# A change to a kernel

A Trainium2 kernel in raw Bass. Each change is traced through the code before it is run; then its result is given, and at the end why.

## The inputs

From the reference program:

~~~python
kernel_name = 'mk_perceiver_d4_seqx_r2_40ef1f'
~~~

The reference program's inputs, by name, type and shape:

~~~text
x: float32 [8, 64, 512]
ctx_1024: float32 [8, 512, 512]
mask_BxSxS2_ff0: float32 [8, 64, 512]
L0_xattn_Wq: float32 [512, 512]
L0_xattn_bq: float32 [512]
L0_xattn_Wk: float32 [512, 512]
L0_xattn_bk: float32 [512]
L0_xattn_Wv: float32 [512, 512]
L0_xattn_bv: float32 [512]
L0_xattn_Wo: float32 [512, 512]
L0_xattn_bo: float32 [512]
L0_attn_w_qkv: float32 [1536, 512]
L0_attn_w_proj: float32 [512, 512]
L0_ffn_ln_scale: float32 [512]
L0_ffn_ln_bias: float32 [512]
L0_ffn_gate_w: float32 [8, 512]
L0_ffn_Wg: float32 [8, 512, 1024]
L0_ffn_Wu: float32 [8, 512, 1024]
L0_ffn_Wd: float32 [8, 1024, 512]
L0_ffn_sWg: float32 [512, 1024]
L0_ffn_sWu: float32 [512, 1024]
L0_ffn_sWd: float32 [1024, 512]
L1_xattn_Wq: float32 [512, 512]
L1_xattn_Wk: float32 [512, 512]
L1_xattn_Wv: float32 [512, 512]
L1_xattn_Wo: float32 [512, 512]
L1_xattn_pre_g: float32 [512]
L1_xattn_pre_b: float32 [512]
L1_xattn_ln_g: float32 [512]
L1_xattn_ln_b: float32 [512]
L1_attn_in_proj_W: float32 [4096, 512]
L1_attn_in_proj_b: float32 [4096]
L1_attn_conv_w: float32 [1024, 4]
L1_attn_conv_b: float32 [1024]
L1_attn_dyn_W: float32 [96, 1024]
L1_attn_dyn_b: float32 [96]
L1_attn_dt_c: float32 [32]
L1_attn_selB_W: float32 [64, 1024]
L1_attn_selC_W: float32 [64, 1024]
L1_attn_seldt_W: float32 [32, 1024]
L1_attn_beta_W: float32 [32, 1024]
L1_attn_beta_b: float32 [32]
L1_attn_rg_W: float32 [32, 1024]
L1_attn_rg_b: float32 [32]
L1_attn_ug_W: float32 [32, 1024]
L1_attn_ug_b: float32 [32]
L1_attn_Q_W: float32 [2048, 1024]
L1_attn_out_W: float32 [512, 1024]
L1_attn_D: float32 [1024]
L1_attn_rms_w: float32 [512]
L1_attn_gn_w: float32 [1024]
L1_attn_gn_b: float32 [1024]
L1_ffn_gate_W: float32 [512, 4]
L1_ffn_gate_b: float32 [4]
L1_ffn_W1: float32 [4, 512, 512]
L1_ffn_b1: float32 [4, 512]
L1_ffn_g1: float32 [4, 512]
L1_ffn_be1: float32 [4, 512]
L1_ffn_W2: float32 [4, 512, 512]
L1_ffn_b2: float32 [4, 512]
L1_ffn_g2: float32 [4, 512]
L1_ffn_be2: float32 [4, 512]
L2_xattn_Wq: float32 [512, 512]
L2_xattn_bq: float32 [512]
L2_xattn_Wk: float32 [512, 512]
L2_xattn_bk: float32 [512]
L2_xattn_Wv: float32 [512, 512]
L2_xattn_bv: float32 [512]
L2_attn_ln1_g: float32 [2, 512]
L2_attn_ln1_b: float32 [2, 512]
L2_attn_wq: float32 [2, 512, 512]
L2_attn_bq: float32 [2, 512]
L2_attn_wk: float32 [2, 512, 512]
L2_attn_bk: float32 [2, 512]
L2_attn_wv: float32 [2, 512, 512]
L2_attn_bv: float32 [2, 512]
L2_attn_wo: float32 [2, 512, 512]
L2_attn_bo: float32 [2, 512]
L2_attn_ln2_g: float32 [2, 512]
L2_attn_ln2_b: float32 [2, 512]
L2_attn_w1: float32 [2, 512, 2048]
L2_attn_b1: float32 [2, 2048]
L2_attn_w2: float32 [2, 2048, 512]
L2_attn_b2: float32 [2, 512]
L2_attn_lnf_g: float32 [512]
L2_attn_lnf_b: float32 [512]
L2_ffn_Wg: float32 [512, 8]
L2_ffn_W1: float32 [8, 512, 2048]
L2_ffn_W2: float32 [8, 2048, 512]
L3_xattn_Wq: float32 [512, 512]
L3_xattn_bq: float32 [512]
L3_xattn_Wk: float32 [512, 512]
L3_xattn_bk: float32 [512]
L3_xattn_Wv: float32 [512, 512]
L3_xattn_bv: float32 [512]
L3_xattn_Wo: float32 [512, 512]
L3_xattn_bo: float32 [512]
L3_attn_Wq: float32 [512, 512]
L3_attn_bq: float32 [512]
L3_attn_Wk: float32 [512, 512]
L3_attn_bk: float32 [512]
L3_attn_Wv: float32 [512, 512]
L3_attn_bv: float32 [512]
L3_attn_Wo: float32 [512, 512]
L3_attn_bo: float32 [512]
L3_attn_W1: float32 [512, 2048]
L3_attn_b1: float32 [2048]
L3_attn_W2: float32 [2048, 512]
L3_attn_b2: float32 [512]
L3_attn_g1: float32 [512]
L3_attn_beta1: float32 [512]
L3_attn_g2: float32 [512]
L3_attn_beta2: float32 [512]
L3_ffn_gate_w: float32 [32, 512]
L3_ffn_gate_b: float32 [32]
L3_ffn_w1: float32 [32, 513, 2048]
L3_ffn_w2: float32 [32, 2049, 512]
~~~

## The kernel

This version passes the check below. Parts that the changes do not touch are left out, as marked.

~~~python
from contextlib import ExitStack, contextmanager
import numpy as np
import concourse.bass as bass
from concourse import mybir
F32 = mybir.dt.float32
ACT = mybir.ActivationFunctionType
ALU = mybir.AluOpType
X = mybir.AxisListType.X
P = 128
B, S, D = 8, 64, 512
N = B * S
T = N // P
C = D // P
SK = 512
KC = SK // P
class Signal:
    times = 1
    def __init__(self, sem):
        self.sem, self.made, self.base = sem, 0, 0
    def up(self, n=1):
        self.made += n * Signal.times
        return self.sem, n
    def at(self, n):
        return self.sem, self.base + n
@contextmanager
def repeat(eng, n):
    with eng.Fori(0, n) as i:
        Signal.times = n
        yield i
        Signal.times = 1
class Chain:
    def __init__(self, eng, steps, i=0, per=0):
        self.eng, self.steps, self.i, self.per = eng, steps, i, per
        self.start = steps.made
        self.n = 0
    def __call__(self, ins):
        ins.then_inc(*self.steps.up())
        self.n += 1
        self.eng.wait_ge(self.steps.sem, self.start + self.n + (self.i * self.per if self.per else 0))
    def end(self):
        assert not self.per or self.n == self.per, (self.n, self.per)
class Machine:
    def __init__(self, nc, ctx, d):
        self.nc, self.ctx, self.d = nc, ctx, d
        self.marks, self.idle = {}, []
        self.count = 0
        self.x = self.sb("x_tokens", [P, T, D])
        self.y = self.sb("normed_tokens", [P, T, D])
        self.yT = self.sb("normed_features", [P, C, N])
        self.ident = self.sb("identity", [P, P])
        self.ones = self.sb("ones_row", [1, P])
        self.minus_half = self.sb("minus_half", [P, T])
        self.stats = self.sb("stats", [P, T, 6])
        self.mv = self.sb("mean_var", [P, T, 2])
        self.den = self.sb("var_eps", [P, T])
        self.rstd = self.sb("rstd", [P, T])
        self.ps = ctx.enter_context(nc.psum_tensor("banks", [P, 8, 512], F32))
    def sb(self, name, shape):
        return self.ctx.enter_context(self.nc.sbuf_tensor(name, shape, F32))
    @contextmanager
    def local(self, **shapes):
        with ExitStack() as s:
            self.count += 1
            yield [s.enter_context(self.nc.sbuf_tensor(f"{n}_{self.count}", sh, F32)) for n, sh in shapes.items()]
    def sig(self, name):
        if name not in self.marks:
            if not self.idle:
                self.count += 1
                self.idle.append(Signal(self.ctx.enter_context(self.nc.semaphore(f"{name}_{self.count}"))))
# ... lines 70 to 75 stand in the diff
        self.marks = {}
    @contextmanager
    def block(self, *credits):
        for s in self.marks.values():
            s.base = s.made
        if credits:
            with self.nc.Block() as b:
                @b.gpsimd
                def _(pool):
                    for signal, n in credits:
                        pool.sem_inc(*signal.up(n))
        with self.nc.Block() as b:
            yield b
def constants(m):
    made, x_landed = m.sig("constants_made"), m.sig("x_landed")
    with m.block() as block:
        @block.gpsimd
        def _(pool):
            step = Chain(pool, made)
            step(pool.memset(m.ident[:], 0.0))
            step(pool.affine_select(out=m.ident[:], in_=m.ident[:], compare_op=ALU.not_equal, fill=1.0,
                                    base=0, pattern=[[-1, P]], channel_multiplier=1))
# ... lines 98 to 100 left out
        def _(sp):
            sp.dma_start(m.x[:], m.d["x"]).then_inc(*x_landed.up(16))
            sp.wait_ge(*x_landed.at(16))
def start_loads(sp, ahead):
    for signal, *pairs in (ahead if isinstance(ahead, list) else [ahead] if ahead else []):
        for dst, src in pairs:
            sp.dma_start(dst, src).then_inc(*signal.up(16))
# ... lines 108 to 112 left out
def normalise(m, dst, src, eps, rms=False, dstT=None, scale=None, bias=None, ahead=None, vectors=None):
    summed, ready, rooted = m.sig("moments_step"), m.sig("variance_ready"), m.sig("rstd_ready")
    normed, turned = m.sig("tile_normed"), m.sig("turned")
    with m.block() as block:
        send(block, ahead)
        landed = (vectors.sem, vectors.made) if vectors else None
        def take(eng, c):
            eng.wait_ge(*turned.at(c + 1))
            if eng is m.nc.scalar:
                m.nc.scalar.activation(dstT[:, c, :], m.ps[:, c, :], ACT.Identity,
                                       bias=0.0 if bias is None else bias[:, c:c + 1],
                                       scale=1.0 if scale is None else scale[:, c:c + 1])
# ... lines 125 to 132 left out
        def _(dve):
# ... lines 134 to 155 left out
            if dstT is not None:
                if landed:
                    dve.wait_ge(*landed)
# ... lines 159 to 164 left out
        if dstT is not None:
            @block.tensor
            def _(pe):
                for c in range(C):
# ... lines 169 to 172 left out
                    ins.then_inc(*turned.up())
            @block.scalar
            def _(act):
                if landed:
                    act.wait_ge(*landed)
                for c in range(0, C, 2):
                    take(act, c)
def linear_features(m, outs, kchunks=C, sent=None, ahead=None, beside=None):
    landed = [m.sig(f"weights_landed_{i}") for i in range(len(outs))]
# ... lines 182 to 184 left out
    with m.block() as block:
        first = (sent.sem, sent.made) if sent else landed[0].at(16)
        @block.sync
        def _(sp):
            for o, (_, w, buf, _, _, _) in enumerate(outs):
                if o or not sent:
                    sp.dma_start(buf[:], w).then_inc(*landed[o].up(16))
            start_loads(sp, ahead)
        @block.tensor
        def _(pe):
            for n, (o, mm) in enumerate(work):
                _, _, buf, srcT, _, _ = outs[o]
                if mm == 0:
                    pe.wait_ge(*(landed[o].at(16) if o else first))
# ... lines 199 to 206 left out
        def take(eng, mine, signal):
            for n, (o, mm) in enumerate(work):
                if on_act[n] != mine:
                    continue
                dstT, _, _, _, bias, f = outs[o]
                eng.wait_ge(*product.at(n + 1))
                if mine:
                    eng.activation(dstT[:, mm, :], m.ps[:, n % 4, :], f,
                                   bias=0.0 if bias is None else bias[:, mm:mm + 1]).then_inc(*signal.up())
# ... lines 216 to 230 left out
def linear_tokens(m, dst, srcT, w, buf, kchunks, brow=None, add=None, sent=None, ahead=None):
    landed, product = m.sig("weights_landed_0"), m.sig("tokens_product")
# ... lines 233 to 271 left out
def cross_attention(m, oT, qT, hd, scale, wkb, wvb, ctxT, kbias=None, vbias=None, mask=None, clip=None, knorm=None,
                    ahead=None):
# ... lines 274 to 276 left out
    R = 4
# ... lines 278 to 284 left out
    turned, turned_taken, attended, o_taken = s("probs_turned"), s("probs_turned_taken"), s("attended"), s("attended_taken")
# ... lines 286 to 289 left out
    with m.local(kT=[P, 2, C, SK], v=[P, 2, KC, D], q2=[P, 2, J, P],
                 pr=[P, R, SK], prT=[P, 2, KC, P], sc=[P, 2, SK], col=[P, 2, J, 4],
                 extra=[P, few, SK], extraT=[P, C if knorm else 1, SK]) as \
            (kT, v, q2, pr, prT, sc, col, extra, extraT), \
            m.block((o_taken, 1), (turned_taken, 2)) as block:
        ps = m.ps
# ... lines 296 to 564 left out
def self_attention(m, oT, qT, kT, v, scale, clip=None, bound=None, custom=False, ahead=None):
    H, hd, R = 16, 32, 4
    s = m.sig
    scored, scores_taken, step_s = s("self_scored"), s("self_scores_taken"), s("self_step")
    centred, powered, inverted, zeroed = s("self_centred"), s("self_exp"), s("self_sum_inverted"), s("self_zeroed")
    probs_ready = s("self_probs_ready")
    turned, turned_taken = s("self_turned"), s("self_turned_taken")
    attended, o_taken = s("self_attended"), s("self_attended_taken")
    with m.local(sc=[P, 3, H, S], bd=[P, 2, H, P], prT=[P, 2, H, P], col=[P, 3, 3, H]) as (sc, bd, prT, col), \
            m.block() as block:
        ps = m.ps
# ... lines 576 to 580 left out
        def _(pe):
# ... lines 582 to 590 left out
            def turn_probs(t):
                pe.wait_ge(*probs_ready.at(t + 1))
                for g in range(R):
# ... lines 594 to 598 left out
                    ins.then_inc(*turned.up())
            def attend(t):
                pe.wait_ge(*turned_taken.at(R * t + R))
                if t >= 1:
                    pe.wait_ge(*o_taken.at(t))
# ... lines 604 to 619 left out
        def _(act):
            def take_scores(t):
# ... lines 622 to 624 left out
                for half in range(2):
                    rows = slice(64 * half, 64 * half + 64)
                    src = ps[rows, 0:R, :].rearrange("p r (c n) -> p r c n", c=R)[:, :, :, 64 * half:64 * half + 64]
                    act.activation(sc[rows, t % 3, :, :].rearrange("p (r c) n -> p r c n", r=R), src, ACT.Copy,
                                   scale=scale).then_inc(*scores_taken.up())
            def power(t):
                act.wait_ge(*centred.at(t + 1))
                act.activation(sc[:, t % 3, :, :], sc[:, t % 3, :, :], ACT.Exp).then_inc(*powered.up())
            def take_turned(t):
                for g in range(R):
                    act.wait_ge(*turned.at(R * t + g + 1))
                    if g == 0 and t >= 2:
                        act.wait_ge(*attended.at(t - 1))
                    act.activation(prT[:, t % 2, R * g:R * g + R, :].rearrange("p g n -> p (g n)"), ps[:, 4 + g % 2, :],
                                   ACT.Copy).then_inc(*turned_taken.up())
# ... lines 640 to 648 left out
        def _(dve):
            step = Chain(dve, step_s)
            def wide(a):
                return a.unsqueeze(2).to_broadcast([P, H, S])
            def rows_of(a):
                return a.unsqueeze(1).to_broadcast([P, H, S])
            def centre(t):
# ... lines 656 to 662 left out
                dve.tensor_tensor(w, w, wide(col[:, t % 3, 0, :]), ALU.subtract).then_inc(*centred.up())
            def finish(t):
                w = sc[:, t % 3, :, :]
                dve.wait_ge(*powered.at(t + 1))
# ... lines 667 to 669 left out
                if custom:
# ... lines 671 to 674 left out
                    dve.reciprocal(col[:, t % 3, 2, :], col[:, t % 3, 1, :]).then_inc(*inverted.up())
                else:
                    dve.reciprocal(col[:, t % 3, 2, :], col[:, t % 3, 1, :]).then_inc(*inverted.up())
                dve.wait_ge(*inverted.at(t + 1))
                if t >= 2:
                    dve.wait_ge(*turned.at(R * t - R))
# ... lines 681 to 691 left out
            def take_output(t):
                dve.wait_ge(*attended.at(t + 1))
                dve.tensor_copy(oT[:, :, t * P:(t + 1) * P],
                                ps[:, 6, :].rearrange("p (c n) -> p c n", c=C)).then_inc(*o_taken.up())
# ... lines 696 to 704 left out
def L0_xattn(m):
    d = m.d
    vectors, out_sent = m.sig("vectors_and_Wq"), m.sig("Wo_sent")
    with m.local(qT=[P, C, N], oT=[P, C, N], w=[P, C, D], bv=[P, D], bo=[P, D], b=[P, 2, C],
                 wkb=[P, C, D], wvb=[P, C, D], ctxT=[P, 2, C, SK]) as (qT, oT, w, bv, bo, b, wkb, wvb, ctxT):
# ... lines 710 to 717 left out
def L0_attn(m):
    d = m.d
    q_sent, v_sent, out_sent = m.sig("Wq_and_masks_sent"), m.sig("Wv_sent"), m.sig("Wo_sent")
    with m.local(qT=[P, C, N], kT=[P, C, N], v=[P, T, D], w=[P, C, D], w2=[P, C, D], w3=[P, C, D],
# ... lines 722 to 724 left out
                            (kT, d["L0_attn_w_k"], w2, m.yT, None, ACT.Identity)], sent=q_sent,
                        ahead=(v_sent, (w3[:], d["L0_attn_w_v"])))
        linear_tokens(m, v, m.yT, None, w3, C, sent=v_sent, ahead=(out_sent, (w[:], d["L0_attn_w_proj"])))
        self_attention(m, m.yT, qT, kT, v, 32 ** -0.5, 100.0, bound[:], custom=True)
        linear_tokens(m, m.x, m.yT, None, w, C, add=m.x, sent=out_sent)
def L3_xattn(m):
    d = m.d
    vectors, out_sent = m.sig("vectors_and_Wq"), m.sig("Wo_sent")
    with m.local(qT=[P, C, N], oT=[P, C, N], w=[P, C, D], bv=[P, D], bo=[P, D], b=[P, 2, C],
                 wkb=[P, C, D], wvb=[P, C, D], ctxT=[P, 2, C, SK]) as (qT, oT, w, bv, bo, b, wkb, wvb, ctxT):
        normalise(m, m.y, m.x, 1e-5, dstT=m.yT, ahead=(
            vectors, (w[:], d["L3_xattn_Wq"]), (b[:, 0, :], d["L3_xattn_bq"]), (b[:, 1, :], d["L3_xattn_bk"]),
            (bv[:], d["L3_xattn_bv"].partition_broadcast(P)), (bo[:], d["L3_xattn_bo"].partition_broadcast(P))))
        linear_features(m, [(qT, None, w, m.yT, b[:, 0, :], ACT.Identity)], sent=vectors,
                        ahead=first_loads(m, wkb, wvb, ctxT, d["L3_xattn_Wk"], d["L3_xattn_Wv"]))
# ... lines 740 to 746 stand in the diff
        @block.tensor
        def _(pe):
# ... lines 749 to 758 stand in the diff
    with m.local(sc=[P, T, E], one=[P, T], cmp=[P, T, E, E], eq=[P, T, E, E], sel=[P, T, E]) as \
            (sc, one, cmp, eq, sel), m.block() as block:
        @block.scalar
        def _(act):
            act.wait_ge(*centred.at(1))
            act.activation(sc[:], sc[:], ACT.Exp).then_inc(*powered.up())
        @block.vector
        def _(dve):
            step = Chain(dve, step_s)
            wide = lambda a: a.unsqueeze(2).to_broadcast([P, T, E])
            step(dve.tensor_copy(sc[:], m.ps[:, 0, 0:T * E].rearrange("p (t e) -> p t e", t=T)))
            step(dve.tensor_reduce(one[:], sc[:], X, ALU.max))
            dve.tensor_tensor(sc[:], sc[:], wide(one[:]), ALU.subtract).then_inc(*centred.up())
            dve.wait_ge(*powered.at(1))
            if normal:
                step(dve.tensor_reduce(one[:], sc[:], X, ALU.add))
                step(dve.reciprocal(one[:], one[:]))
                step(dve.tensor_tensor(sc[:], sc[:], wide(one[:]), ALU.mult))
            for t in range(T):
                mine = sc[:, t, :].unsqueeze(2).to_broadcast([P, E, E])
                other = sc[:, t, :].unsqueeze(1).to_broadcast([P, E, E])
                dve.tensor_tensor(cmp[:, t], other, mine, ALU.is_gt)
                step(dve.tensor_tensor(eq[:, t], other, mine, ALU.is_equal))
                step(dve.tensor_tensor(eq[:, t], eq[:, t], before, ALU.mult))
            step(dve.tensor_tensor(cmp[:], cmp[:], eq[:], ALU.add))
            step(dve.tensor_reduce(sel[:], cmp[:], X, ALU.add))
            step(dve.tensor_scalar(sel[:], sel[:], float(k), None, ALU.is_lt))
            step(dve.tensor_tensor(w[:, :, 0:E], sc[:], sel[:], ALU.mult))
            if renormal:
                step(dve.tensor_reduce(one[:], w[:, :, 0:E], X, ALU.add))
                step(dve.tensor_scalar(one[:], one[:], eps, None, ALU.add))
                step(dve.reciprocal(one[:], one[:]))
                step(dve.tensor_tensor(w[:, :, 0:E], w[:, :, 0:E], wide(one[:]), ALU.mult))
# ... lines 792 to 868 stand in the diff
    vectors, out_sent = m.sig("vectors_and_Wq"), m.sig("Wo_sent")
    with m.local(qT=[P, C, N], oT=[P, C, N], w=[P, C, D], pre=[P, 2, C], ln=[P, 2, C], rows=[P, 2, D],
                 wkb=[P, C, D], wvb=[P, C, D], ctxT=[P, 2, C, SK]) as (qT, oT, w, pre, ln, rows, wkb, wvb, ctxT):
        normalise(m, m.y, m.x, 1e-5, ahead=(
             vectors, (pre[:, 0, :], d["L1_xattn_pre_g"]), (pre[:, 1, :], d["L1_xattn_pre_b"]),
             (ln[:, 0, :], d["L1_xattn_ln_g"]), (ln[:, 1, :], d["L1_xattn_ln_b"]),
             (rows[:, 0, :], d["L1_xattn_ln_g_row"].partition_broadcast(P)),
             (rows[:, 1, :], d["L1_xattn_ln_b_row"].partition_broadcast(P)), (w[:], d["L1_xattn_Wq"])))
        normalise(m, m.y, m.y, 1e-5, dstT=m.yT, scale=pre[:, 0, :], bias=pre[:, 1, :], vectors=vectors)
        linear_features(m, [(qT, None, w, m.yT, None, ACT.Identity)], sent=vectors,
                        ahead=first_loads(m, wkb, wvb, ctxT, d["L1_xattn_Wk"], d["L1_xattn_Wv"]))
        cross_attention(m, oT, qT, 64, 1.0 / temp, wkb, wvb, ctxT,
                        clip=10000.0 * temp, knorm=(pre[:, 0, :], pre[:, 1, :]), ahead=(out_sent, (w[:], d["L1_xattn_Wo"])))
        turn_back(m, m.y, oT)
        normalise(m, m.y, m.y, 1e-5, dstT=m.yT, scale=ln[:, 0, :], bias=ln[:, 1, :])
        product, gelu_done, step_s = m.sig("tokens_product"), m.sig("gelu_done"), m.sig("gelu_step")
        with m.block() as block:
            @block.tensor
            def _(pe):
                pe.wait_ge(out_sent.sem, out_sent.made)
# ... lines 889 to 907 left out
def turn_back(m, dst, srcT):
    turned = m.sig("turned")
    with m.block() as block:
        @block.tensor
        def _(pe):
            for t in range(T):
                for c in range(C):
                    ins = pe.transpose(m.ps[:, t, c * P:(c + 1) * P], srcT[:, c, t * P:(t + 1) * P], m.ident[:])
                ins.then_inc(*turned.up())
        @block.vector
        def _(dve):
            for t in range(T):
                dve.wait_ge(*turned.at(t + 1))
                dve.tensor_copy(dst[:, t, :], m.ps[:, t, :])
def L1_ffn(m):
    d, E = m.d, 4
    s = m.sig
    vectors, first_sent = s("gate_vectors"), s("first_expert_sent")
    w1_landed, w2_landed = s("e1_landed"), s("e2_landed")
    first, second, var_ready, rooted = s("e_first"), s("e_second"), s("e_var"), s("e_rstd")
    hidden, normed, turned, relued, step_s = s("e_hidden_normed"), s("e_normed"), s("e_turned"), s("e_relu"), s("e_step")
    with m.local(w=[P, T, E], gw=[P, C, E], gb=[1, E], before=[P, E, E], w1=[P, C, D], w2=[P, C, D], h=[P, T, D],
# ... lines 930 to 940 left out
        with m.block((normed, 1)) as block:
# ... lines 942 to 955 left out
            def _(pe):
                def products(bank, srcT, weights, bias, signal):
                    for t in range(T):
# ... lines 959 to 961 left out
                        pe.matmul(ps[:, bank + t, :], m.ones[0:1, :], bias, start=False, stop=True)\
                          .then_inc(*signal.up())
                def turn_hidden(e):
                    pe.wait_ge(*hidden.at(e + 1))
                    for c in range(C):
                        for t in range(T):
                            ins = pe.transpose(ps[:, c, t * P:(t + 1) * P], h[:, t, c * P:(c + 1) * P], m.ident[:])
                        ins.then_inc(*turned.up())
                pe.wait_ge(first_sent.sem, first_sent.made)
# ... lines 971 to 985 left out
            def _(act):
                with repeat(act, E) as e:
                    for c in range(C):
                        act.wait_ge(*turned.at(C * e + c + 1))
                        act.activation(hT[:, c, :], ps[:, c, :], ACT.Relu, bias=be1[:, e, c:c + 1],
                                       scale=g1[:, e, c:c + 1]).then_inc(*relued.up())
# ... lines 992 to 1036 left out
def L2_xattn(m):
    d = m.d
    scale = (D / 16) ** 0.5
    s = m.sig
    ctxt_landed, ctx_landed = [s("pair_ctxT_landed0"), s("pair_ctxT_landed1")], [s("pair_ctx_landed0"), s("pair_ctx_landed1")]
    scored, max_ready, powered, scaled = s("pair_scored"), s("pair_max_ready"), s("pair_exp"), s("pair_scaled")
    turned, taken, attended, o_taken, step_s = s("pair_turned"), s("pair_turned_taken"), s("pair_attended"), s("pair_attended_taken"), s("pair_step")
    biased = s("pair_bias_scored")
    with m.local(qT=[P, C, N], q2T=[P, C, N], w=[P, C, D], w2=[P, C, D], b=[P, 2, C], bv=[P, D],
                 ctxT=[P, 2, 2, C, SK], ctx=[P, 2, 2, KC, D]) as (qT, q2T, w, w2, b, bv, ctxT, ctx):
# ... lines 1047 to 1049 left out
        vectors, k_sent = s("vectors_and_Wq"), s("Wk_sent")
# ... lines 1051 to 1057 left out
        with m.local(pr=[P, SK], prT=[P, KC, P], sc=[P, SK],
                     col=[P, T, 4], qb=[P, T]) as (pr, prT, sc, col, qb), m.block() as block:
# ... lines 1060 to 1135 left out
    with m.local(wa=[P, C, FF], wb=[P, FF // P, D], cols2=[P, 2, C], b1c=[P, FF // P], b2r=[P, D]) as \
            (wa, wb, cols2, b1c, b2r):
        with m.local(qT=[P, C, N], kT=[P, C, N], v=[P, T, D], wqo=[P, C, D], wkk=[P, C, D], cols=[P, 6, C],
                     bvr=[P, D], bor=[P, D], bound=[P, S], trig=[P, 2, S], perm=[P, P]) as \
# ... lines 1140 to 1156 left out
        with m.local(h=[P, FF // P, N]) as (h,):
# ... lines 1158 to 1161 left out
    turned, sin_s, cos_s = m.sig("pairs_turned"), m.sig("sin_multiplied"), m.sig("cos_multiplied")
    with m.local(tmp=[P, 2 * C, N]) as (tmp,), m.block() as block:
# ... lines 1164 to 1188 left out
    with m.local(n=[P, T, D]) as (n,):
# ... lines 1190 to 1194 left out
        with m.local(rows=[P, 2, D]) as (rows,):
# ... lines 1196 to 1210 left out
    with m.local(n=[P, T, D]) as (n,):
# ... lines 1212 to 1215 left out
    d, E, F, CAP = m.d, 8, 2048, S // 8
    SL = B * CAP
    s = m.sig
    vectors = s("switch_vectors")
    w1_landed = [[s(f"switch_w1_landed{odd}{i}") for i in range(4)] for odd in range(2)]
    w2_landed = [s(f"switch_w2_landed{i}") for i in range(4)]
    with m.local(xT=[P, C, E + 1, SL], cmbT=[P, E, N], wa=[P, 2, 4, C, 512], wb=[P, 4, 4, D]) as (xT, cmbT, wa, wb):
        with m.local(w=[P, T, E], gw=[P, C, E], before=[P, E, E], earlier=[P, P], place=[P, CAP], one=[P, T, E],
                     disp=[P, T, E, SL], hot=[P, T * E, CAP]) as (w, gw, before, earlier, place, one, disp, hot):
# ... lines 1225 to 1297 left out
        up_done, gelu_done, turned, mine_ready = s("switch_up"), s("switch_gelu"), s("switch_turned"), s("switch_mine_ready")
        taken = [s("switch_turned_taken_dve"), s("switch_turned_taken_act")]
        down_done, o_taken, combined, cleared = s("switch_down"), s("switch_o_taken"), s("switch_combined"), s("switch_cleared")
        HALF = 64
        with m.local(mine=[P, 2, C, SL], cm=[P, 2, N], hq=[P, 2, 512], hT=[P, 2, 512], o=[P, 2, D]) as \
# ... lines 1303 to 1394 left out
    d, E, F = m.d, 32, 2048
    FC = F // P
# ... lines 1397 to 1399 left out
    vectors = s("last_vectors")
    with m.local(kept=[E, B, S], mT=[P, C, E + 1, B], oT=[P, C, B, E], b1c=[P, E, FC], b2c=[P, E, C],
                 wa=[P, 2, Q, F], wb=[P, 2, Q, Q, D], fold=[P, B], gw=[P, C, E], gb=[E, 1]) as \
# ... lines 1403 to 1410 left out
        scored, centred, powered, step_s = s("gate_scored"), s("route_centred"), s("route_exp"), s("route_step")
        kept_ready, k_turned, kt_taken, merged, merged_taken = s("kept_ready"), s("kept_turned"), s("kept_turned_taken"), s("merged"), s("merged_taken")
        with m.local(sc=[E, B, S], left=[E, B, S], top=[E, B, 8], one=[E, B], keptT=[P, T, E]) as \
# ... lines 1414 to 1476 left out
        up_done, down_done, h_copied, h_turned = s("last_up"), s("last_down"), s("last_h_copied"), s("last_h_turned")
        biased, h_ready, parts_copied, summed, o_taken = s("last_biased"), s("last_h_ready"), s("last_parts_copied"), s("last_summed"), s("last_o_taken")
        mine_ready, zeroed = s("last_mine_ready"), s("last_zeroed")
        with m.local(hq=[P, 512], pre=[P, FC, B], h=[P, FC, B4], part=[P, D],
                     mine=[P, 2, C, B4]) as (hq, pre, h, part, mine):
# ... lines 1482 to 1560 left out
        with m.local(o=[E, B, D]) as (o,), m.block() as block:
# ... lines 1562 to 1589 left out
    with m.local(pairs=[P, 6, NC, N], va=[P, NC, N], u=[P, NC, N], W=[P, NC, 512], vecs=[P, 8, NC], convw=[P, NC, 4],
                 inb=[P, 4 * NC], rmsw=[P, C]) as (pairs, va, u, W, vecs, convw, inb, rmsw):
        key = pairs[:, 4:6]
        flat = lambda a: a.rearrange("p c n -> p (c n)")
        weights = [flat(a).rearrange("p (k n) -> p k n", k=C) for a in (W[:], pairs[:, 2], pairs[:, 3])]
        out_sent = s("out_weights_sent")
        vectors, k_sent, small_sent = s("vectors_and_V"), s("K0_sent"), s("small_sent")
# ... lines 1597 to 1612 left out
        with m.local(quantT=[P, 2, N], qw=[P, 2, NC, P], mean=[P, P]) as (quantT, qw, mean):
# ... lines 1614 to 1619 left out
        linear_tokens(m, m.x, va, None, W, NC, m.y, m.x, sent=out_sent)
def convolution(m, u, v, w, vecs):
    NC = 8
    done, step_s = m.sig("convolved"), m.sig("conv_step")
    def convolve(dve):
        step = Chain(dve, step_s)
# ... lines 1626 to 1641 left out
class SmallParts:
    def __init__(self, pairs, W):
        H, NC = 32, 8
        NS = 11 * H
        self.weights = W[:].rearrange("p c n -> p (c n)")[:, 0:NC * NS].rearrange("p (c n) -> p c n", c=NC)
# ... lines 1647 to 1834 left out
def L1_scan(m, pairs, q, u, qw):
    NC = 8
# ... lines 1837 to 1841 left out
    UNROLL = 7
# ... lines 1843 to 1929 left out
def L1_gate_and_norm(m, y, u, z, squares, zw, mean, z_landed, vecs, inb, ahead):
    NC, CB = 8, 8 * B
# ... lines 1932 to 2016 left out
def _lay_out(inputs):
# ... lines 2018 to 2087 left out
    NC, H = 8, 32
# ... lines 2089 to 2138 left out
~~~

## The check

Each version is built for the chip and then run in the instruction-level simulator with its race detector on. The run must end, and the outputs must be finite and agree with the reference within bounds. A version can fail by a data race, a semaphore race, a deadlock, NaN or inf, wrong values, a read of memory that it has not written, or a refusal by the build. The simulator fills memory that was never written with NaN and refuses most reads of bytes that still belong to an earlier tile.

## Change 1, to the kernel above

~~~diff
--- before.py
+++ after.py
@@ -70,6 +70,10 @@
             s = self.idle.pop()
             s.base = s.made
             self.marks[name] = s
+        return self.marks[name]
+    def fresh(self, name):
+        self.count += 1
+        self.marks[name] = Signal(self.ctx.enter_context(self.nc.semaphore(f"{name}_{self.count}")))
         return self.marks[name]
     def stage_done(self):
         self.idle += self.marks.values()
@@ -740,7 +744,7 @@
         cross_attention(m, oT, qT, 32, 32 ** -0.5, wkb, wvb, ctxT, b[:, 1, :], bv[:],
                         ahead=(out_sent, (w[:], d["L3_xattn_Wo"])))
         linear_tokens(m, m.x, oT, None, w, C, bo[:], m.x, sent=out_sent)
-def gate_scores(m, weights, srcT, E, brow=None, sent=None, ahead=None):
+def gate_scores(m, weights, srcT, E, brow=None, sent=None, ahead=None, bank=0):
     scored = m.sig("gate_scored")
     with m.block() as block:
         send(block, ahead)
@@ -749,10 +753,10 @@
             pe.wait_ge(sent.sem, sent.made)
             for t in range(T):
                 for c in range(C):
-                    ins = pe.matmul(m.ps[:, 0, t * E:(t + 1) * E], srcT[:, c, t * P:(t + 1) * P], weights[:, c, :],
+                    ins = pe.matmul(m.ps[:, bank, t * E:(t + 1) * E], srcT[:, c, t * P:(t + 1) * P], weights[:, c, :],
                                     start=(c == 0), stop=(c == C - 1 and brow is None))
                 if brow is not None:
-                    ins = pe.matmul(m.ps[:, 0, t * E:(t + 1) * E], m.ones[0:1, :], brow, start=False, stop=True)
+                    ins = pe.matmul(m.ps[:, bank, t * E:(t + 1) * E], m.ones[0:1, :], brow, start=False, stop=True)
             ins.then_inc(*scored.up())
 def route(m, w, E, k, before, normal, eps=0.0, renormal=True):
     step_s, centred, powered = m.sig("route_step"), m.sig("route_centred"), m.sig("route_exp")
@@ -792,77 +796,325 @@
 def L0_ffn(m):
     d, E, F = m.d, 8, 1024
     FC = F // P
+    H = 64
+    SLOTS = 2 * N // H + E - 1
+    PAIRS = (SLOTS + 1) // 2
+    MORE = SLOTS - E
+    UNIT = C * F
+    R = 8
+    SHARED_AFTER = 3
     s = m.sig
-    vectors, up_landed, down_landed = s("gate_vectors"), s("gated_up_landed"), s("gated_down_landed")
-    with m.local(w=[P, T, E + 1], wg=[P, C, F], wu=[P, C, F], wd=[P, FC, D]) as (w, wg, wu, wd):
-        with m.local(z=[P, T, D], zT=[P, C, N], ln=[P, 2, C], gw=[P, C, E], before=[P, E, E]) as \
-                (z, zT, ln, gw, before):
-            normalise(m, m.y, m.x, 1e-5, dstT=m.yT, ahead=(
-                vectors, (ln[:, 0, :], d["L0_ffn_ln_scale"]), (ln[:, 1, :], d["L0_ffn_ln_bias"]),
-                (gw[:], d["L0_ffn_gate_w"]), (before[:], d["before8"].partition_broadcast(P))))
-            normalise(m, z, m.y, 1e-5, dstT=zT, scale=ln[:, 0, :], bias=ln[:, 1, :], vectors=vectors,
-                      ahead=(up_landed, (wg[:], d["L0_ffn_Wg"][0]), (wu[:], d["L0_ffn_Wu"][0])))
-            gate_scores(m, gw, zT, E, sent=vectors, ahead=(down_landed, (wd[:], d["L0_ffn_Wd"][0])))
-            route(m, w, E, 2, before[:], True, 1e-5)
-        up_done, silu_done, h_ready = s("gated_up_product"), s("gated_silu"), s("gated_h_ready")
-        down_done, added, one_set = s("gated_down_product"), s("gated_added"), s("shared_gate_set")
-        with m.local(sg=[P, 2, N], h=[P, FC, N]) as (sg, h), m.block((h_ready, 1), (added, T)) as block:
+    units, freed = [], []
+    def in_order(*group):
+        units.extend(group)
+        freed.extend([len(units)] * len(group))
+    in_order(("Wg", E), ("Wu", E))
+    for p in range(PAIRS):
+        for name in ("Wg", "Wu", "Wd"):
+            in_order(*[(name, ("slot", slot)) for slot in (2 * p, 2 * p + 1) if slot < SLOTS])
+        if p == SHARED_AFTER:
+            in_order(("Wd", E))
+    where = {key: u for u, key in enumerate(units)}
+    vectors = s("gate_vectors")
+    landed = [s(f"unit_landed{r}") for r in range(R)]
+    rows_x = m.nc.dram_tensor("slot_inputs", (PAIRS * P, D), F32, kind="Internal").ap()
+    rows_y = m.nc.dram_tensor("slot_outputs", (PAIRS * P, D), F32, kind="Internal").ap()
+    with m.local(ring=[P, R, UNIT], gw=[P, C, E], before=[P, E, E], place=[P, E]) as (ring, gw, before, place):
+        def up_unit(u):
+            return ring[:, u % R, :].rearrange("p (k f) -> p k f", k=C)
+        def down_unit(u):
+            return ring[:, u % R, :].rearrange("p (k f) -> p k f", k=FC)
+        def into_ring(u):
+            return up_unit(u) if units[u][0] != "Wd" else down_unit(u)
+        def static_source(u):
+            name, key = units[u]
+            return d[f"L0_ffn_{name}"][key if key == E else key[1]]
+        with m.local(z=[P, T, D], zT=[P, C, N], ln=[P, 2, C]) as (z, zT, ln):
+            normalise(m, m.y, m.x, 1e-5, dstT=m.yT, ahead=[
+                (vectors, (ln[:, 0, :], d["L0_ffn_ln_scale"]), (ln[:, 1, :], d["L0_ffn_ln_bias"]),
+                 (gw[:], d["L0_ffn_gate_w"]), (before[:], d["before8"].partition_broadcast(P)),
+                 (place[:], d["place"].partition_broadcast(P))),
+                *[(landed[u], (into_ring(u), static_source(u))) for u in range(R)]])
+            normalise(m, z, m.y, 1e-5, dstT=zT, scale=ln[:, 0, :], bias=ln[:, 1, :], vectors=vectors)
+            gate_scores(m, gw, zT, E, sent=vectors, bank=6)
+        made, centred, powered, step_s = s("sort_constants"), s("route_centred"), s("route_exp"), s("route_step")
+        chosen, ranked, placed, ids_ready = s("chosen"), s("ranked"), s("placed"), s("slot_ids_ready")
+        filled, scattered, stored = m.fresh("slots_filled"), m.fresh("scattered"), [m.fresh(f"slot_stored{i}") for i in range(2)]
+        x_landed, x_turned, x_taken = [m.fresh(f"slot_x_landed{i}") for i in range(2)], s("slot_x_turned"), s("slot_x_taken")
+        read = s("unit_read")
+        up_done, silu_done, hs_ready = s("shared_up"), s("shared_silu"), s("shared_h_ready")
+        shared_done, shared_added = s("shared_down"), s("shared_added")
+        gate_done, lift_done, gate_silu, h_ready = s("slot_gate"), s("slot_lift"), s("slot_silu"), s("slot_h_ready")
+        turned, act_took, dve_took = s("slot_h_turned"), s("slot_hT_act"), s("slot_hT_dve")
+        down_done, o_taken, back = s("slot_down"), s("slot_o_taken"), [m.fresh(f"rows_back{t}") for t in range(T)]
+        with m.local(hs=[P, FC, N], xt=[P, 2, D], xT=[P, 2, C, P], sg=[P, 2, 512], h=[P, F], hT=[P, FC, P], o=[P, 2, D],
+                     w=[P, T, E], sc=[P, T, E], sel=[P, T, E], pos=[P, T, E], tmp=[P, T, E], one=[P, T],
+                     cmp=[P, T, E, E], eq=[P, T, E, E], tri=[P, P], full=[P, P], nb=[P, 4, E], least=[P, 2, T],
+                     share=[P, 2, T], marks=[1, 2 * E], idf=[1, 2 * E]) as \
+                (hs, xt, xT, sg, h, hT, o, w, sc, sel, pos, tmp, one, cmp, eq, tri, full, nb, least, share, marks, idf), \
+                m.nc.sbuf_tensor("slot_of_token", [P, 2, T], mybir.dt.uint32) as where_to, \
+                m.nc.sbuf_tensor("expert_of_slot", [1, 2 * E], mybir.dt.int32) as ids, \
+                m.block() as block:
             ps = m.ps
             @block.sync
             def _(sp):
-                with repeat(sp, E) as e:
-                    sp.wait_ge(*h_ready.at(1 + FC * e + FC))
-                    sp.dma_start(wg[:], d["L0_ffn_Wg"][e + 1]).then_inc(*up_landed.up(16))
-                    sp.dma_start(wu[:], d["L0_ffn_Wu"][e + 1]).then_inc(*up_landed.up(16))
-                    sp.wait_ge(*added.at(T + T * e + T))
-                    sp.dma_start(wd[:], d["L0_ffn_Wd"][e + 1]).then_inc(*down_landed.up(16))
+                for u in range(R, len(units)):
+                    name, key = units[u]
+                    sp.wait_ge(*read.at(freed[u - R]))
+                    if key != E and key[1] >= E:
+                        if u == where[("Wg", ("slot", E))]:
+                            sp.wait_ge(*ids_ready.at(1))
+                        i = key[1] - E
+                        expert = sp.value_load(ids[0:1, i:i + 1], min_val=0, max_val=E)
+                        source = d[f"L0_ffn_{name}"][bass.ds(expert, 1)].rearrange("o p k f -> p (o k) f")
+                    else:
+                        source = static_source(u)
+                    sp.dma_start(into_ring(u), source).then_inc(*landed[u % R].up(16))
             @block.gpsimd
             def _(pool):
-                pool.memset(w[:, :, E:E + 1], 1.0).then_inc(*one_set.up())
+                step = Chain(pool, made)
+                pool.memset(h[:], 0.0)
+                pool.memset(tri[:], 1.0)
+                step(pool.memset(full[:], 1.0))
+                step(pool.affine_select(out=tri[:], in_=tri[:], compare_op=ALU.is_gt, fill=0.0,
+                                        base=0, pattern=[[1, P]], channel_multiplier=-1))
+                for p in range(PAIRS):
+                    pool.dma_start(rows_x[p * P:(p + 1) * P, :], h[:, 0:D]).then_inc(*filled.up(16))
+                pool.wait_ge(*filled.at(16 * PAIRS))
+                pool.wait_ge(*placed.at(1))
+                for i in range(2):
+                    for t in range(T):
+                        pool.indirect_dma_start(
+                            out=rows_x, out_offset=bass.IndirectOffsetOnAxis(ap=where_to[:, i, t:t + 1], axis=0),
+                            in_=m.y[:, t, :], in_offset=None).then_inc(*scattered.up(16))
+                pool.wait_ge(*scattered.at(32 * T))
+                def load(p):
+                    pool.dma_start(xt[:, p % 2, :], rows_x[p * P:(p + 1) * P, :]).then_inc(*x_landed[p % 2].up(16))
+                load(0)
+                load(1)
+                for p in range(PAIRS):
+                    if p + 2 < PAIRS:
+                        pool.wait_ge(*x_turned.at(p + 1))
+                        load(p + 2)
+                    rows = P if 2 * p + 1 < SLOTS else H
+                    pool.wait_ge(*o_taken.at(p + 1))
+                    pool.dma_start(rows_y[p * P:p * P + rows, :], o[0:rows, p % 2, :]).then_inc(*stored[p % 2].up(16))
+                for i in range(2):
+                    pool.wait_ge(*stored[i].at(16 * (PAIRS // 2)))
+                for t in range(T):
+                    for i in range(2):
+                        pool.indirect_dma_start(
+                            out=hs[:, 2 * t + i, :], out_offset=None, in_=rows_y,
+                            in_offset=bass.IndirectOffsetOnAxis(ap=where_to[:, i, t:t + 1], axis=0))\
+                            .then_inc(*back[t].up(16))
             @block.tensor
             def _(pe):
-                with repeat(pe, E + 1) as e:
-                    pe.wait_ge(*up_landed.at(32 * e))
-                    for n in range(FC):
-                        if n >= 2:
-                            pe.wait_ge(*h_ready.at(FC * e + n))
-                        for half, wb in ((0, wg), (1, wu)):
+                def await_unit(u):
+                    pe.wait_ge(*landed[u % R].at(16 * (u // R)))
+                def rank():
+                    pe.wait_ge(*chosen.at(1))
+                    pe.wait_ge(*made.at(2))
+                    for t in range(T):
+                        for before_t in range(t):
+                            pe.matmul(ps[:, 5, t * E:(t + 1) * E], full[:], sel[:, before_t, :],
+                                      start=(before_t == 0), stop=False)
+                        pe.matmul(ps[:, 5, t * E:(t + 1) * E], tri[:], sel[:, t, :], start=(t == 0), stop=True)
+                    for t in range(T):
+                        ins = pe.matmul(ps[:, 5, T * E:(T + 1) * E], full[:], sel[:, t, :],
+                                        start=(t == 0), stop=(t == T - 1))
+                    ins.then_inc(*ranked.up())
+                def turn_x(p):
+                    pe.wait_ge(*x_landed[p % 2].at(16 * (p // 2 + 1)))
+                    if p:
+                        pe.wait_ge(*x_taken.at(p))
+                    for c in range(C):
+                        ins = pe.transpose(ps[:, 7, c * P:(c + 1) * P], xt[:, p % 2, c * P:(c + 1) * P], m.ident[:])
+                    ins.then_inc(*x_turned.up())
+                await_unit(0)
+                await_unit(1)
+                for n in range(FC):
+                    if n >= 2:
+                        pe.wait_ge(*hs_ready.at(n - 1))
+                    for half, wb in ((0, up_unit(0)), (1, up_unit(1))):
+                        for k in range(C):
+                            ins = pe.matmul(ps[:, 2 * half + n % 2, :], wb[:, k, n * P:(n + 1) * P], m.yT[:, k, :],
+                                            start=(k == 0), stop=(k == C - 1))
+                    ins.then_inc(*up_done.up())
+                    if n == 1:
+                        rank()
+                pe.wait_ge(*hs_ready.at(FC))
+                pe.sem_inc(*read.up(2))
+                turn_x(0)
+                for p in range(PAIRS):
+                    sides = [slot for slot in (2 * p, 2 * p + 1) if slot < SLOTS]
+                    pe.wait_ge(*x_taken.at(p + 1))
+                    for kind, (name, signal) in enumerate((("Wg", gate_done), ("Wu", lift_done))):
+                        for slot in sides:
+                            await_unit(where[(name, ("slot", slot))])
+                        for half in range(2):
+                            if p == SHARED_AFTER + 1:
+                                pe.wait_ge(*shared_added.at(2 * kind + half + 1))
                             for k in range(C):
-                                ins = pe.matmul(ps[:, 2 * half + n % 2, :], wb[:, k, n * P:(n + 1) * P],
-                                                m.yT[:, k, :], start=(k == 0), stop=(k == C - 1))
-                        ins.then_inc(*up_done.up())
-                    pe.wait_ge(*down_landed.at(16 * e))
-                    for t in range(T):
-                        pe.wait_ge(*added.at(T * e + t + 1))
-                        for k in range(FC):
-                            if t == 0 and k >= FC - 2:
-                                pe.wait_ge(*h_ready.at(1 + FC * e + k + 1))
-                            ins = pe.matmul(ps[:, 4 + t, :], h[:, k, t * P:(t + 1) * P], wd[:, k, :],
+                                for side, slot in enumerate(sides):
+                                    wb = up_unit(where[(name, ("slot", slot))])
+                                    ins = pe.matmul(ps[H * side:H * side + H, 2 * kind + half, :],
+                                                    xT[:, p % 2, k, H * side:H * side + H],
+                                                    wb[:, k, 512 * half:512 * half + 512],
+                                                    start=(k == 0), stop=(k == C - 1))
+                            ins.then_inc(*signal.up())
+                        pe.wait_ge(*signal.at(2 * p + 2))
+                        pe.sem_inc(*read.up(len(sides)))
+                    if p + 1 < PAIRS:
+                        turn_x(p + 1)
+                    for half in range(2):
+                        pe.wait_ge(*h_ready.at(2 * p + half + 1))
+                        for i in range(4):
+                            c = 4 * half + i
+                            ins = pe.transpose(ps[:, 4 + half, i * P:(i + 1) * P], h[:, c * P:(c + 1) * P], m.ident[:])
+                        ins.then_inc(*turned.up())
+                    for slot in sides:
+                        await_unit(where[("Wd", ("slot", slot))])
+                    if p:
+                        pe.wait_ge(*o_taken.at(p))
+                    for k in range(FC):
+                        if k % 4 == 0:
+                            pe.wait_ge(*(dve_took if k else act_took).at(p + 1))
+                        for side, slot in enumerate(sides):
+                            ins = pe.matmul(ps[H * side:H * side + H, 6, :], hT[:, k, H * side:H * side + H],
+                                            down_unit(where[("Wd", ("slot", slot))])[:, k, :],
                                             start=(k == 0), stop=(k == FC - 1))
-                        ins.then_inc(*down_done.up())
+                    ins.then_inc(*down_done.up())
+                    pe.wait_ge(*down_done.at(p + 1))
+                    pe.sem_inc(*read.up(len(sides)))
+                    if p == SHARED_AFTER:
+                        u = where[("Wd", E)]
+                        await_unit(u)
+                        for t in range(T):
+                            for k in range(FC):
+                                ins = pe.matmul(ps[:, t, :], hs[:, k, t * P:(t + 1) * P], down_unit(u)[:, k, :],
+                                                start=(k == 0), stop=(k == FC - 1))
+                            ins.then_inc(*shared_done.up())
+                        pe.wait_ge(*shared_done.at(T))
+                        pe.sem_inc(*read.up())
             @block.scalar
             def _(act):
-                with repeat(act, E + 1) as e:
-                    for n in range(FC):
-                        act.wait_ge(*up_done.at(FC * e + n + 1))
-                        if n >= 2:
-                            act.wait_ge(*h_ready.at(FC * e + n))
-                        else:
-                            act.wait_ge(*h_ready.at(1 + FC * e))
-                        act.activation(sg[:, n % 2, :], ps[:, n % 2, :], ACT.Silu).then_inc(*silu_done.up())
+                act.wait_ge(*centred.at(1))
+                act.activation(sc[:], sc[:], ACT.Exp).then_inc(*powered.up())
+                for n in range(FC):
+                    act.wait_ge(*up_done.at(n + 1))
+                    if n >= 2:
+                        act.wait_ge(*hs_ready.at(n - 1))
+                    act.activation(sg[:, n % 2, :], ps[:, n % 2, :], ACT.Silu).then_inc(*silu_done.up())
+                def take_x(p):
+                    act.wait_ge(*x_turned.at(p + 1))
+                    act.activation(xT[:, p % 2, :, :], ps[:, 7, :].rearrange("p (c n) -> p c n", c=C), ACT.Copy)\
+                       .then_inc(*x_taken.up())
+                act.wait_ge(*hs_ready.at(FC))
+                take_x(0)
+                for p in range(PAIRS):
+                    for half in range(2):
+                        act.wait_ge(*gate_done.at(2 * p + half + 1))
+                        act.activation(sg[:, half, :], ps[:, half, :], ACT.Silu).then_inc(*gate_silu.up())
+                    if p + 1 < PAIRS:
+                        take_x(p + 1)
+                    act.wait_ge(*turned.at(2 * p + 1))
+                    act.activation(hT[:, 0:4, :], ps[:, 4, :].rearrange("p (c n) -> p c n", c=4), ACT.Copy)\
+                       .then_inc(*act_took.up())
+                    act.wait_ge(*down_done.at(p + 1))
+                    if p >= 2:
+                        act.wait_ge(*stored[p % 2].at(16 * (p // 2)))
+                    act.activation(o[:, p % 2, :], ps[:, 6, :], ACT.Copy).then_inc(*o_taken.up())
             @block.vector
             def _(dve):
-                dve.wait_ge(*one_set.at(1))
-                with repeat(dve, E + 1) as e:
-                    for n in range(FC):
-                        dve.wait_ge(*silu_done.at(FC * e + n + 1))
-                        dve.tensor_tensor(h[:, n, :], ps[:, 2 + n % 2, :], sg[:, n % 2, :], ALU.mult)\
+                step = Chain(dve, step_s)
+                wide = lambda a: a.unsqueeze(2).to_broadcast([P, T, E])
+                each = lambda a: a.unsqueeze(1).to_broadcast([P, T, E])
+                def shared_h(n):
+                    dve.wait_ge(*silu_done.at(n + 1))
+                    dve.tensor_tensor(hs[:, n, :], ps[:, 2 + n % 2, :], sg[:, n % 2, :], ALU.mult).then_inc(*hs_ready.up())
+                step(dve.tensor_copy(sc[:], ps[:, 6, 0:T * E].rearrange("p (t e) -> p t e", t=T)))
+                step(dve.tensor_reduce(one[:], sc[:], X, ALU.max))
+                dve.tensor_tensor(sc[:], sc[:], wide(one[:]), ALU.subtract).then_inc(*centred.up())
+                dve.wait_ge(*powered.at(1))
+                step(dve.tensor_reduce(one[:], sc[:], X, ALU.add))
+                step(dve.reciprocal(one[:], one[:]))
+                step(dve.tensor_tensor(sc[:], sc[:], wide(one[:]), ALU.mult))
+                for t in range(T):
+                    mine = sc[:, t, :].unsqueeze(2).to_broadcast([P, E, E])
+                    other = sc[:, t, :].unsqueeze(1).to_broadcast([P, E, E])
+                    dve.tensor_tensor(cmp[:, t], other, mine, ALU.is_gt)
+                    ins = dve.tensor_tensor(eq[:, t], other, mine, ALU.is_equal)
+                step(ins)
+                step(dve.tensor_tensor(eq[:].rearrange("p t e f -> p t (e f)"), eq[:].rearrange("p t e f -> p t (e f)"),
+                                       before[:].rearrange("p e f -> p (e f)").unsqueeze(1).to_broadcast([P, T, E * E]),
+                                       ALU.mult))
+                step(dve.tensor_tensor(cmp[:], cmp[:], eq[:], ALU.add))
+                step(dve.tensor_reduce(sel[:], cmp[:], X, ALU.add))
+                dve.tensor_scalar(sel[:], sel[:], 2.0, None, ALU.is_lt).then_inc(*chosen.up())
+                dve.wait_ge(*chosen.at(1))
+                step(dve.tensor_tensor(w[:], sc[:], sel[:], ALU.mult))
+                step(dve.tensor_reduce(one[:], w[:], X, ALU.add))
+                step(dve.tensor_scalar(one[:], one[:], 1e-5, None, ALU.add))
+                step(dve.reciprocal(one[:], one[:]))
+                step(dve.tensor_tensor(w[:], w[:], wide(one[:]), ALU.mult))
+                dve.tensor_scalar(nb[:, 3, :], place[:], -float(H), float(H * (E - 1)), ALU.mult, ALU.add)
+                dve.tensor_copy(marks[0:1, 0:E], place[0:1, :])
+                dve.tensor_scalar(marks[0:1, E:2 * E], place[0:1, :], float(E), None, ALU.add)
+                step(dve.tensor_scalar(place[:], place[:], float(H), None, ALU.mult))
+                shared_h(0)
+                shared_h(1)
+                dve.wait_ge(*ranked.at(1))
+                counts, ranks = ps[:, 5, T * E:(T + 1) * E], ps[:, 5, 0:T * E].rearrange("p (t e) -> p t e", t=T)
+                step(dve.tensor_tensor(cmp[:, 0], counts.unsqueeze(2).to_broadcast([P, E, E]),
+                                       place[:].unsqueeze(1).to_broadcast([P, E, E]), ALU.is_gt))
+                step(dve.tensor_reduce(nb[:, 0, :], cmp[:, 0], X, ALU.add))
+                step(dve.tensor_scalar(nb[:, 0, :], nb[:, 0, :], -1.0, 0.0, ALU.add, ALU.max))
+                step(dve.tensor_tensor(cmp[:, 0], nb[:, 0, :].unsqueeze(1).to_broadcast([P, E, E]), before[:], ALU.mult))
+                step(dve.tensor_reduce(nb[:, 1, :], cmp[:, 0], X, ALU.add))
+                step(dve.scalar_tensor_tensor(nb[:, 2, :], nb[:, 1, :], float(H), nb[:, 3, :], ALU.mult, ALU.add))
+                dve.tensor_tensor(pos[:], ranks, each(place[:]), ALU.add)
+                step(dve.scalar_tensor_tensor(tmp[:], ranks, H - 0.5, each(nb[:, 2, :]), ALU.is_gt, ALU.mult))
+                step(dve.tensor_tensor(pos[:], pos[:], tmp[:], ALU.add))
+                dve.scalar_tensor_tensor(tmp[:], sel[:], -4096.0, pos[:], ALU.mult, ALU.add)
+                step(dve.tensor_tensor(pos[:], pos[:], sel[:], ALU.mult))
+                dve.tensor_reduce(least[:, 0, :], tmp[:], X, ALU.min)
+                step(dve.tensor_reduce(least[:, 1, :], pos[:], X, ALU.max))
+                dve.tensor_scalar(where_to[:, 0, :], least[:, 0, :], 4096.0, None, ALU.add)
+                dve.tensor_copy(where_to[:, 1, :], least[:, 1, :]).then_inc(*placed.up())
+                shared_h(2)
+                step(dve.tensor_tensor(nb[:, 1, :], nb[:, 1, :], nb[:, 0, :], ALU.add))
+                sorted_by = cmp[0:1, 0:2].rearrange("p a b c -> p (a b) c")
+                step(dve.tensor_tensor(sorted_by, nb[0:1, 1, :].unsqueeze(1).to_broadcast([1, 2 * E, E]),
+                                       marks[:].unsqueeze(2).to_broadcast([1, 2 * E, E]), ALU.is_le))
+                step(dve.tensor_reduce(idf[:], sorted_by, X, ALU.add))
+                dve.tensor_copy(ids[:], idf[:]).then_inc(*ids_ready.up())
+                dve.tensor_tensor(tmp[:], tmp[:], wide(least[:, 0, :]), ALU.is_equal)
+                step(dve.tensor_tensor(pos[:], pos[:], wide(least[:, 1, :]), ALU.is_equal))
+                dve.tensor_tensor(tmp[:], tmp[:], w[:], ALU.mult)
+                step(dve.tensor_tensor(pos[:], pos[:], w[:], ALU.mult))
+                dve.tensor_reduce(share[:, 0, :], tmp[:], X, ALU.add)
+                step(dve.tensor_reduce(share[:, 1, :], pos[:], X, ALU.add))
+                for n in range(3, FC):
+                    shared_h(n)
+                dve.wait_ge(*filled.at(16 * PAIRS))
+                for p in range(PAIRS):
+                    for half in range(2):
+                        dve.wait_ge(*gate_silu.at(2 * p + half + 1))
+                        dve.wait_ge(*lift_done.at(2 * p + half + 1))
+                        dve.tensor_tensor(h[:, 512 * half:512 * half + 512], ps[:, 2 + half, :], sg[:, half, :], ALU.mult)\
                            .then_inc(*h_ready.up())
+                    dve.wait_ge(*turned.at(2 * p + 2))
+                    dve.tensor_copy(hT[:, 4:8, :], ps[:, 5, :].rearrange("p (c n) -> p c n", c=4)).then_inc(*dve_took.up())
+                    if p == SHARED_AFTER:
+                        for t in range(T):
+                            dve.wait_ge(*shared_done.at(t + 1))
+                            dve.tensor_tensor(m.x[:, t, :], ps[:, t, :], m.x[:, t, :], ALU.add).then_inc(*shared_added.up())
+                for i in range(2):
                     for t in range(T):
-                        dve.wait_ge(*down_done.at(T * e + t + 1))
-                        dve.wait_ge(*added.at(T * e + t + 1))
-                        dve.scalar_tensor_tensor(m.x[:, t, :], ps[:, 4 + t, :], w[:, t, bass.ds(e, 1)], m.x[:, t, :],
-                                                 ALU.mult, ALU.add).then_inc(*added.up())
+                        dve.wait_ge(*back[t].at(32))
+                        ins = dve.scalar_tensor_tensor(m.x[:, t, :], hs[:, 2 * t + i, :], share[:, i, t:t + 1], m.x[:, t, :],
+                                                       ALU.mult, ALU.add)
+                    step(ins)
 def L1_xattn(m):
     d = m.d
     temp = float(D) ** 0.5
~~~

### Trace

1. Hunks in diff order.
 - `fresh` makes a semaphore outside the idle list.
 - `gate_scores` gets `bank=0`, replacing the literal PSUM bank 0.
 - `L0_ffn` is rewritten. Weights stream through `ring` (8 units of 4096 fp32). Tokens are sorted into 64-row slots through DRAM `rows_x`/`rows_y`, and slots run in pairs on banks 0-7. Routing is inlined, and SP loads expert ids with `value_load`.

2. Constants: SLOTS = 2·512/64+7 = 23, PAIRS = 12, units = 2+3·23+1 = 72. Is space short? Persistent tensors take 25,776 bytes; ring, gw, before and place 131,488. The inner set takes hs 16,384 plus six of 4,096, plus about 4,144 small, so about 45,104. The sum is 202,368, against about 208 KiB. It fits.

3. `fresh` and bases. `block` sets `s.base = s.made`. The first normalise issues units 0-7, one 16 per `landed[r]`, so in the main block the base already includes that 16. `await_unit(0)` waits base+0, which is the first landing; unit 8 waits base+16, unit 71 (u//8 = 8) base+128. SP issues into slot 7 for u = 15..71, eight more loads. Counts agree. Fresh signals start at 0 and are used only by Pool DMAs in this stage, in line with the rule on DMA semaphores starting at 0.

4. `gate_scores(..., bank=6)`: the DVE reads `ps[:, 6, 0:T * E]` in the next block, while PE immediately writes banks 0-3. PE first rewrites bank 6 at pair 0's down product, long after `chosen`. `vectors` now carries `place` too, and its `made` is waited on before use.

5. Ring order. `freed`: shared Wg, Wu at 2; then pair 0 gives 4, 6, 8; pair 3 ends at 26 and shared Wd makes 27. PE does `read.up(2)` after `hs_ready.at(FC)`, then `read.up(len(sides))` after waiting on its own `signal` or `down_done`, so the sequencer-side increment follows completed matmuls. SP's unit 8 waits 2, unit 10 waits 4, unit 71 waits freed[63]. Can PE need u before u-8 is read? Groups hold at most two units and are consumed in list order, so no cycle.

6. Constants on Pool: memset h, tri, full, and only `full` carries the step. Each Pool core works in order on its own partitions, so full's completion on all eight cores covers tri and h. `tri[p, j]` stays 1 where j-p > 0, giving exclusive ranks. Twelve fills read h; the DVE's first h write waits `filled.at(192)`.

7. `rank()` in bank 5: groups are finished one after another; t=1 starts at before_t=0 and adds tri. The `start` of the next group clears bits but keeps data, as the Trainium skill's PSUM page states, and no older group resumes. Counts go to columns 32-39.

8. Route arithmetic. nb0 = max(ceil(count/64)-1, 0); nb1 is its exclusive prefix; nb2 = 64·nb1 - 64e + 448. A rank of 64 lands at 64·(8+nb1), the first extra slot. Worst case is 23 slots, so rows stay below 1472. For chosen experts `tmp` = pos-4096 is negative and the rest nonnegative, so min and max give the two distinct rows. Ids count experts whose inclusive prefix is at most i: 0..8, and index 8 exists, since the old code read `[e + 1]` up to 8. This needs `place` to be 0..7; `_lay_out` is left out.

9. DVE neighbours without a step: `tmp` from pos then `pos` rewritten; nb3, marks then `place` rescaled. These are reads before a later write on one engine in order. Every read of a fresh result follows a `step` on that or a later instruction, or another wait that covers it. `where_to[:, 0]` precedes the instruction carrying `placed` on the same FIFO. Each PSUM-reading op has one PSUM tensor input.

10. Shared up. PE n=0,1, then rank waits `chosen`, which the DVE raises before `shared_h(0)`; n=2 waits `hs_ready.at(1)`. The DVE waits `ranked` after shared_h(1). `placed` precedes shared_h(2), so Pool proceeds. No cycle.

11. Pool DMAs. Eight scatters run in flight together into `rows_x`. Do they overlap? All (token, choice) rows are distinct by step 8, so the bytes are disjoint; a detector treating each scatter as covering the whole AP would flag them, and the page gives no such rule. They follow `filled.at(192)`, and loads follow `scattered.at(128)` = 8·16. `load(p+2)` waits `x_turned.at(p+1)`. Store p+2 needs `o_taken.at(p+3)`, for which ACT waited `stored` through store p, so one semaphore never has two in flight stores. Final 96 = 6·16 each. Last pair stores 64 rows; rows from 1472 are not gathered.

12. Pair loop, p=0, 5, 11. Two sides write partitions 0-63 and 64-127 of one bank with interleaved `start`: different quadrants, hence independent. PE enters pair p after `down_done.at(p)`, which needed act_took and dve_took, so banks 0-5, sg, h and hT are free. Bank 7 waits `x_taken.at(p)`; bank 6 waits `o_taken.at(p)`. At p=11 only side 0 is written; ACT and DVE read stale finite values from pair 10 above partition 63, and these are dropped at the store.

13. Liveness: turn_x(p+1) needs load(p+1), issued in Pool's iteration p-1 before its wait on `o_taken.at(p)`. ACT's take_x(p+1) follows gate_silu, which does not depend on it. At p=3 banks 0-3 take the shared down product; at p=4 each bank waits `shared_added.at(2*kind+half+1)`, matching bank t.

14. Tail. Gathers overwrite hs after all stores, which follow PE's shared down product. `back[t].at(32)` covers both gathers. `step(ins)` after i=0 orders the second add into m.x; the first add into m.x follows PE's wait on `shared_added`.

15. SP's `value_load` runs 45 times in an unrolled loop. Could registers run out? The Trainium skill does not say how many exist or how they are recycled; this stays an open build risk. Reads of `ids` follow `ids_ready.at(1)`, placed before the first unit whose slot is at least 8.

16. Nothing found breaks on any schedule. The riskiest new access is the scatter into `rows_x` with loads behind it, closed by `pool.wait_ge(*scattered.at(32 * T))`. Remaining doubts are the detector's view of concurrent scatters and the register count. The forecast is a pass.

Verdict before the run: it passes the check (chance of passing: 69 in 100).

### Result

The version failed with a data race.

~~~text
RaceCondition: Single-core race (core 0)
WRITE(place_46) without proper synchronization with prior op READ(place_46) which is DVE instruction #544, but this WRITE is only synchronized with DVE instructions through #541.
Prior Instruction I-4907 : DVE TensorScalarPtr out=[dt.float32@marks_58_set+8:[[16, 1], [1, 8]]] in=[dt.float32@place_46_set:[[8, 1], [1, 8]], 8] op0=AluOpType.add reverse0=False op1=AluOpType.bypass reverse1=False apply_transpose=False is_tensor_scalar_addr=False is_scalar_tensor_tensor=False is_tensor_tensor_scan=False negate_second_output=False 
Current Instruction I-4908 : DVE TensorScalarPtr out=[dt.float32@place_46_set:[[8, 128], [1, 8]]] in=[dt.float32@place_46_set:[[8, 128], [1, 8]], 64] op0=AluOpType.mult reverse0=False op1=AluOpType.bypass reverse1=False apply_transpose=False is_tensor_scalar_addr=False is_scalar_tensor_tensor=False is_tensor_tensor_scan=False negate_second_output=False  update:S[xattn_step_34]++1
~~~

## Trying a fix

The message's current instruction, I-4908, rescales `place` by 64. The prior one, I-4907 (DVE #544), adds 8 to `place` to fill `marks[0:1, E:2 * E]`. The last awaited `step` is the scaling of `w`, #541; the `nb[:, 3, :]` write is #542, the first `marks` copy #543. All three read `place` and none is awaited, so the rescaling waits through #541 only. The rewritten `L0_ffn` added these lines; queue order alone does not satisfy the check for this write after a read on the DVE. A wait on #544 must precede the rescaling; wrapping that instruction in `step` covers #542 and #543 too. The same slip follows: `tmp` is made from `pos` with -4096.0, then `pos` is multiplied by `sel` in place. That reader needs a `step` too.

~~~diff
--- before.py
+++ after.py
@@ -1060,5 +1060,5 @@
                 dve.tensor_scalar(nb[:, 3, :], place[:], -float(H), float(H * (E - 1)), ALU.mult, ALU.add)
                 dve.tensor_copy(marks[0:1, 0:E], place[0:1, :])
-                dve.tensor_scalar(marks[0:1, E:2 * E], place[0:1, :], float(E), None, ALU.add)
+                step(dve.tensor_scalar(marks[0:1, E:2 * E], place[0:1, :], float(E), None, ALU.add))
                 step(dve.tensor_scalar(place[:], place[:], float(H), None, ALU.mult))
                 shared_h(0)
@@ -1076,5 +1076,5 @@
                 step(dve.scalar_tensor_tensor(tmp[:], ranks, H - 0.5, each(nb[:, 2, :]), ALU.is_gt, ALU.mult))
                 step(dve.tensor_tensor(pos[:], pos[:], tmp[:], ALU.add))
-                dve.scalar_tensor_tensor(tmp[:], sel[:], -4096.0, pos[:], ALU.mult, ALU.add)
+                step(dve.scalar_tensor_tensor(tmp[:], sel[:], -4096.0, pos[:], ALU.mult, ALU.add))
                 step(dve.tensor_tensor(pos[:], pos[:], sel[:], ALU.mult))
                 dve.tensor_reduce(least[:, 0, :], tmp[:], X, ALU.min)
~~~

Each in-place write of `place` and `pos` now follows a wait on its last reader. `Chain` counts its own steps with `per` at 0, so two more increments shift no other count; no space is added and no new cycle arises, since each wait is for the DVE's own earlier instruction. The other DVE rewrites printed are stepped or ordered through another engine. Left open are the eight concurrent scatters into `rows_x`, the `value_load` registers and left-out lines, so a hidden second fault remains possible. Chance of passing: 70 in 100.

The patched version stopped with an error in the simulator.

~~~text
RuntimeError: Attempt to update semaphore #150 rows_back3_57 but it's being used by a software dma
~~~

### A second try, on top of the first

The first race is no longer reported; the stop now is at semaphore #150, `rows_back3_57`, a fault of the same change that the race hid. `fresh` makes a new semaphore but also stores it in `self.marks`. Pool's gathers raise `back[3]`, which makes it a software-DMA semaphore. `stage_done` then adds all `self.marks.values()` to `self.idle`, and `sig` takes `self.idle.pop()`, the last entry. `back[3]` is the last signal `L0_ffn` creates, so the next stage's first `sig` likely gets it and raises it from another issuer. A repair can keep all ten fresh semaphores out of recycling. Returning the `Signal` without storing it does so at the source; `block` need not rebase it, since its counts start at 0 and serve one block.

~~~diff
--- before.py
+++ after.py
@@ -74,6 +74,5 @@
     def fresh(self, name):
         self.count += 1
-        self.marks[name] = Signal(self.ctx.enter_context(self.nc.semaphore(f"{name}_{self.count}")))
-        return self.marks[name]
+        return Signal(self.ctx.enter_context(self.nc.semaphore(f"{name}_{self.count}")))
     def stage_done(self):
         self.idle += self.marks.values()
~~~

No later `sig` can receive a semaphore that Pool's DMAs raised, and `at` keeps base 0, so waits such as 192, 128 and 32 stay as they were. Up to ten more semaphores may be created by later stages; with #150 the number here and 256 in all, that should fit. The message likely comes from the following stage, which suggests `L0_ffn` itself ran. Left are value errors and faults in later, left-out stages, which passed before. Chance of passing: 86 in 100.

The patched version passed the check.

The run confirms both repairs together; the patched version was not run on a chip. It cures both faults and keeps the sorted slots, at the price of two more waits on the DVE and the reuse of ten semaphores. "That reader needs a `step` too" is unproven: no run reported `pos`, and its `step` may be extra order. "A wait on #544 must precede the rescaling" is too strong: a separate destination would serve. The second try's next user is a guess at left-out lines.

## Why change 1 failed

The first rule comes from the check's message: program order on the DVE did not count as ordering this write after that read. `L0_ffn` had no `place` tile before the change. In `route`, each in-place rewrite has a wait in front of it that covers the earlier reads and writes of its tile: a `Chain` step, or `centred` and `powered` across engines.

The checker's reach over the `tmp`/`pos` pair is not shown by any run printed. It has the same form, but there both instructions cover all partitions, while the reported read covers one and the write 128. No run printed isolates whether the extent matters.

For the chip, the Trainium skill's page "VectorE: DVE Perf Modes" describes a drain after each op, says that a next op that is not held starts earlier, and reports stale results for read-after-write. No run printed shows whether this write-after-read does harm on a chip.

The second rule comes from the second message: while a semaphore is, in the message's words, "being used by a software dma", the simulator refuses another kind of update to it. `fresh` met half of this by giving Pool's DMAs new semaphores, but it left them in `marks`, from where they reached `idle`. Here the software DMAs' ownership lasted beyond the stage.

The trace in hindsight. Step 9 went wrong. It had the exact place, "nb3, marks then `place` rescaled", and closed it with "These are reads before a later write on one engine in order". That took FIFO order on the DVE as sufficient without testing it against the race detector, and cited no rule for write-after-read. The same sentence dismissed the `tmp`/`pos` pair; no run reported it, and the patched version steps it anyway.

Step 3 missed the second fault. It noted that fresh signals "are used only by Pool DMAs in this stage" and checked their start at 0, but not where they go afterwards. Step 1 called them "outside the idle list", while `fresh` wrote `self.marks[name]` and the printed `stage_done` line adds `self.marks.values()` to `idle`.

Recounted and sound: the space total of 202,368 bytes in step 2 and the 45 loads in step 15. Step 16 kept the scatters and the registers as the remaining doubts; the patched version passed with both untouched, and both real faults were left out.

To carry over. When a DVE tile is rewritten after bare reads of it, check for a completion wait between the last read and the rewrite; program order alone was not accepted here. When a semaphore is set apart for software DMAs, follow it past the end of its stage as well: no recycling list may hand it to another kind of user while the simulator still counts it as being used by a software DMA.
